# A change to a kernel

A Trainium2 kernel in raw Bass. Each change is traced through the code before it is run; then its result is given, and at the end why.

## The inputs

From the reference program:

~~~python
kernel_name = 'mk_gnn_resnorm_d2_gnn_r16_fe69d6'
_drawn_inputs = setup_inputs
def setup_inputs(seed: int=0):
    np.random.seed(seed)
    _w = jnp.asarray
    def _rec_inputs():
        import jax
        import jax.numpy as jnp
        _gk = jax.random.key(seed)
        x = -0.0004402 + 1 * jax.random.normal(jax.random.fold_in(_gk, 1), (6250, 16), jnp.float32)
        src = jax.random.randint(jax.random.fold_in(_gk, 2), (200000,), 0, 6250, jnp.int32)
        dst = jax.random.randint(jax.random.fold_in(_gk, 3), (200000,), 0, 6250, jnp.int32)
        _o = jnp.argsort(dst, stable=True)
        src = src[_o]
        dst = dst[_o]
        edge_attr_16 = -3.57403e-05 + 0.999761 * jax.random.normal(jax.random.fold_in(_gk, 12), (200000, 16), jnp.float32)
        return (x, src, dst, edge_attr_16)
    x, src, dst, edge_attr_16 = _rec_inputs()
    def _L0_gnn_setup():
        import jax, jax.numpy as jnp
        import numpy as np
        N_NODES = 1875
        N_EDGES = 18750
        IN_FEATS = 16
        OUT_FEATS = 16
        EDGE_DIM = 16
        key = jax.random.key(seed)
        ks = jax.random.split(key, 8)
        feat = jax.random.normal(ks[0], (N_NODES, IN_FEATS), dtype=jnp.float32)
        efeat = jax.random.normal(ks[1], (N_EDGES, EDGE_DIM), dtype=jnp.float32)
        W_msg = jax.random.normal(ks[2], (EDGE_DIM, IN_FEATS * OUT_FEATS), dtype=jnp.float32) * 0.1
        b_msg = jnp.zeros((IN_FEATS * OUT_FEATS,), dtype=jnp.float32)
        W_attn = jax.random.normal(ks[3], (EDGE_DIM, IN_FEATS * OUT_FEATS), dtype=jnp.float32) * 0.1
        b_attn = jnp.zeros((IN_FEATS * OUT_FEATS,), dtype=jnp.float32)
        src = jax.random.randint(ks[4], (N_EDGES,), 0, N_NODES, dtype=jnp.int32)
        dst = jax.random.randint(ks[5], (N_EDGES,), 0, N_NODES, dtype=jnp.int32)
        return {'feat': feat, 'efeat': efeat, 'W_msg': W_msg, 'b_msg': b_msg, 'W_attn': W_attn, 'b_attn': b_attn, 'src': src, 'dst': dst}
    _L0_gnn_all = _L0_gnn_setup()
    _L0_gnn_in = {k: v for k, v in _L0_gnn_all.items() if k in ('W_msg', 'b_msg', 'W_attn', 'b_attn')}
    del _L0_gnn_all
    def _L1_gnn_setup():
        import jax, jax.numpy as jnp
        import numpy as np
        N_NODES = 6250
        N_EDGES = 200000
        D_FEAT = 16
        key = jax.random.key(seed)
        k1, k2, k3 = jax.random.split(key, 3)
        x = jax.random.normal(k1, (N_NODES, D_FEAT), dtype=jnp.float32)
        edge_index = jax.random.randint(k2, (2, N_EDGES), 0, N_NODES, dtype=jnp.int64)
        edge_attr = jax.random.normal(k3, (N_EDGES, D_FEAT), dtype=jnp.float32)
        return {'x': x, 'edge_index': edge_index, 'edge_attr': edge_attr}
    _L1_gnn_all = _L1_gnn_setup()
    _L1_gnn_in = {k: v for k, v in _L1_gnn_all.items() if k in ()}
    del _L1_gnn_all
    return {'x': x, 'src': src, 'dst': dst, 'edge_attr_16': edge_attr_16, 'L0_gnn_W_msg': _L0_gnn_in['W_msg'], 'L0_gnn_b_msg': _L0_gnn_in['b_msg'], 'L0_gnn_W_attn': _L0_gnn_in['W_attn'], 'L0_gnn_b_attn': _L0_gnn_in['b_attn']}
def setup_inputs(seed=0):
    import zlib
    import numpy as np
    out = dict(_drawn_inputs(seed))
    spreads = {'L0_gnn_b_msg': (0.0, 0.1), 'L0_gnn_b_attn': (0.0, 0.1)}
    factors = {}
    for name, (base, spread) in spreads.items():
        noise = np.random.default_rng([zlib.crc32(name.encode()), seed]).standard_normal(out[name].shape)
        drawn = base * np.exp(spread * noise) if base else spread * noise
        out[name] = jnp.asarray(drawn.astype(out[name].dtype))
    for name, factor in factors.items():
        out[name] = (out[name] * factor).astype(out[name].dtype)
    return out
~~~

## The kernel

This version passes the check below. Parts that the changes do not touch are left out, as marked.

~~~python
import concourse.bass as bass
from concourse import mybir
from contextlib import ExitStack
import math
N = 6250
E = 200000
L = 8
NC = 49
NP = 128 * NC
EB = 512
NB = 391
EC = 1563
# ... lines 13 to 17 left out
ARENA = 47878
RC = 240
# ... lines 20 to 31 left out
def plan(upto):
    done, t = [-5, -1], 0
    while len(done) < NQ:
        if upto(t + 1) >= min(CH * (len(done) + 1), EC):
            done.append(t)
        else:
            t += 1
# ... lines 39 to 46 stand in the diff
NBT = NB + 5
FAKE = 32 * (NP - N)
# ... lines 49 to 55 stand in the diff
GRP, FIRST, LAST = [], [], []
for k in range(NC):
    FIRST.append(len(GRP))
    for a, n in enumerate(sizes(DEG[k])):
        GRP.append((k, sum(sizes(DEG[k])[:a]), n, a))
    LAST.append(len(GRP) - 1)
NGR = len(GRP)
PAIR, FROM = [], []
for g in range(NGR):
    FROM.append(len(PAIR))
    PAIR += [(g, 2 * x) for x in range(GRP[g][2] // 2)]
FROM.append(len(PAIR))
RING = 66
AT, OLD, at, held = [], [], 0, []
for g in range(NGR):
    n = GRP[g][2]
    if at + n > RING:
        at = 0
    over = [h for h, lo, m in held if lo < at + n and at < lo + m]
    held = [(h, lo, m) for h, lo, m in held if h not in over] + [(g, at, n)]
    AT.append(at)
    OLD.append(max(over) if over else None)
    at += n
STEPS, MADE, USED, p, c = [], {}, {}, 0, 0
while c < NGR:
    i = len(STEPS)
    cons = c if MADE.get(LAST[GRP[c][0]], i) < i else None
    spare = cons is not None and p < NGR and i % 12 == 6 and c + 1 < NGR and p > LAST[GRP[c + 1][0]]
    prod = p if not spare and p < NGR and (OLD[p] is None or USED.get(OLD[p], i) <= i - 2) else None
    STEPS.append((prod, cons))
    if prod is not None:
        MADE[p] = i
        p += 1
# ... lines 89 to 95 stand in the diff
    k, n = GRP[g][0], GRP[g][2]
    if at + n > FR:
        at = 0
    over = [h for h, lo, m in held if lo < at + n and at < lo + m] + [LAST[k - 4]] * (k >= 4)
    held = [(h, lo, m) for h, lo, m in held if h not in over] + [(g, at, n)]
    FAT.append(at)
    FOLD.append(max(over) if over else None)
    at += n
SEGS = [[g] for g in range(LAST[0] + 1)]
for g in range(LAST[0] + 1, NGR):
    if GRP[g][0] < NC - 1 and g > FIRST[GRP[g][0]] and FAT[g] > FAT[g - 1]:
# ... lines 107 to 109 left out
HMS = [x + 1 for x, seg in enumerate(SEGS) for g in seg]
FINS = {USED[LAST[k]]: k for k in range(NC)}
NST = len(STEPS) + 4
def gnn_kernel(nc, xt, dst, src, ea, es, wc, cst, cst2, out):
    f32, bf16, i32 = mybir.dt.float32, mybir.dt.bfloat16, mybir.dt.int32
    ALU, ACT, AX = mybir.AluOpType, mybir.ActivationFunctionType, mybir.AxisListType
    RECD = nc.dram_tensor("rec_d", [EP, RW], i32, kind="Internal").ap()
# ... lines 117 to 126 left out
    with ctx:
        def sb(name, shape, dt=f32):
            return ctx.enter_context(nc.sbuf_tensor(name, shape, dt))
        def sem(name):
            return ctx.enter_context(nc.semaphore(name))
        AR = sb("AR", [128, ARENA])
        def arena(lowest=0):
            used = [lowest]
            def take(shape, dt=f32):
                size = math.prod(shape[1:])
                words = size // 2 if dt == bf16 else size
                lo = used[0]
                used[0] += words + words % 2
                assert used[0] <= ARENA, used[0]
                x = AR[0:shape[0], lo:lo + words]
                x = x if dt == f32 else x.bitcast(dt)
                dims = "abcd"[:len(shape) - 1]
                if len(shape) > 2:
                    x = x.rearrange(f"p ({' '.join(dims)}) -> p {' '.join(dims)}", **dict(zip(dims, shape[1:])))
# ... lines 146 to 160 stand in the diff
        FB = prep([128, NB])
        JK = prep([128, 512])
        WF = prep([17, 512])
        WD = prep([17, 512])
        FLW = prep([1, 512], bf16)
        WH = prep([17, 3, 512], bf16)
        WSQ = prep([17, 512])
        XL = prep([125, 800])
        BK = prep([128, EB])
# ... lines 170 to 190 stand in the diff
        IDN, TRI, E127 = CS[:, 0:128], CS[:, 128:256], CS[:, 256:257]
        NVAL, RID, IO8 = CS[:, 257:307], CS[:, 307:547], CS[:, 547:555]
        SENT, ONE = CS[0:1, 555:557], CS[0:1, 557:685]
        IOTA, CAPB = CS[:, 692:820], CS[:, 820 + LOB:820 + LOB + HB]
        IDB = sb("IDB", [128, 128], bf16)
        BC = sb("BC", [128, 50])
        QF = sb("QF", [128, 50])
        QI = sb("QI", [128, 50], i32)
        EM = gen([128, 3, L * 512])
        BF = RH.rearrange("p c v k -> p (c v k)")[:, 0:4096].rearrange("p (b e) -> p b e", b=8)
        CB = sb("CB", [128, 50])
        SS = sb("SS", [128, 50])
        DG = sb("DG", [128, NC])
        T1 = gen([128, NC])
        TI = gen([128, NC], i32)
        TJ = gen([128, NC], i32)
# ... lines 207 to 210 left out
        TOT = sb("TOT", [1, 1], i32)
        SI = gen([128, NC], i32)
        GI = gen([128, NC], i32)
# ... lines 214 to 216 left out
        GJ = gen([128, NC], i32)
        GK = gen([128, NC], i32)
# ... lines 219 to 285 left out
        xoff = [0, 17 * DEG[0], 17 * (DEG[0] + DEG[1])]
        XE = reg([128, 17 * (DEG[0] + DEG[1] + DEG[2])], i32)
# ... lines 288 to 299 left out
        DEGR = reg([128, NC])
        POS = reg([128, NC])
        NODE = reg([128, NC], i32)
# ... lines 303 to 311 left out
        CNTB = sb("CNTB", [128, HB])
        LASTP = sb("LASTP", [128, HB + 1])
        VIO = sb("VIO", [128, 1])
        PW = ctx.enter_context(nc.psum_tensor("PW", [128, 4, 512], f32))
        PTB = ctx.enter_context(nc.psum_tensor("PTB", [128, L * 128], bf16))
        PX = ctx.enter_context(nc.psum_tensor("PX", [128, 3, 512], f32))
        PMB = PX[:, 0, :]
# ... lines 319 to 328 left out
        S = {n: sem(n) for n in names}
# ... lines 330 to 338 left out
        d_xe = [sem(f"d_xe{i}") for i in range(3)]
        d_ea = [sem(f"d_ea{i}") for i in range(2)]
        d_h0 = [sem(f"d_h0_{a}") for a in range(LAST[0] + 1)]
        d_hl = [sem(f"d_hl{a}") for a in range(LAST[NC - 1] - FIRST[NC - 1] + 1)]
# ... lines 343 to 355 left out
        def hg_sem(g):
            k, j0, n, a = GRP[g]
            return d_h0[a] if k == 0 else d_hl[a] if k == NC - 1 else d_h[k % 4]
        def hg_count(g):
            k, j0, n, a = GRP[g]
            if k in (0, NC - 1):
                return 16 * min(n, CAPS[k] - j0)
            return 16 * sum(CAPS[x] for x in range(1, k + 1) if x % 4 == k % 4)
        def em(g, lo=0, hi=None):
            hi = GRP[g][2] if hi is None else hi
            return EMR[:, 512 * (AT[g] + lo):512 * (AT[g] + hi)]
        def feat(g, lo=0, hi=None):
            k, j0, n, a = GRP[g]
            hi = n if hi is None else hi
            return HGF[:, 16 * (FAT[g] + lo):16 * (FAT[g] + hi)]
        def edge(k):
            lo = xoff[k % 3]
            return XE[:, lo:lo + 17 * DEG[k]].bitcast(f32).rearrange("p (j w) -> p j w", w=17)[:, :, 1:17]
        def part(k, lo, hi):
            return XP[:, roff[k % 2]:roff[k % 2] + DEG[k], lo:hi]
        def upper(x):
            return x.bitcast(bf16)[:, :, 1::2]
        def twice(x):
            return x.unsqueeze(2).broadcast_to([128, x.shape[1], 2, 16])
        block = ctx.enter_context(nc.Block())
        @block.sync
        def _(sp):
            sp.dma_start(FI[:, :], dst.rearrange("(b e) -> e b", e=EB)[0:1, 1:1 + NB],
                         allow_slow_non_contiguous=True).then_inc(S["d_f"], 16)
            sp.dma_start(CS[:, :], cst).then_inc(S["d_cs"], 16)
            sp.dma_start(WF[:, :], wc).then_inc(S["d_w"], 16)
            sp.dma_start(XL[:, :], xt[0:N, :].rearrange("(p c) w -> p (c w)", p=125)).then_inc(S["d_x"], 16)
            sp.dma_start(CS2[:, :], cst2).then_inc(S["d_c2"], 16)
            def features(q):
                n = min(QE, EC - QE * q)
# ... lines 391 to 396 stand in the diff
            sp.wait_ge(S["g_m"], 2)
            for k, part in enumerate((0, 0, 0, 1, 1, 2)):
                sp.dma_start(WS[16 * k:16 * k + 16, :], WH[0:16, part, :]).then_inc(S["d_w2"], 16)
# ... lines 400 to 405 left out
            def regular():
                sp.wait_ge(S["d_y"], 16 * NC)
                sp.dma_start(XNN, xt[0:NP, :].rearrange("(p c) k -> p c k", c=NC)).then_inc(S["d_xn"], 16)
# ... lines 409 to 413 left out
                sp.dma_start(out[127 * NC:N, :].unsqueeze(0), YB[127:128, 0:N - 127 * NC, :]).then_inc(S["d_out"], 16)
                sp.wait_ge(S["d_out"], 48)
            def general():
# ... lines 417 to 427 left out
                def record(q):
# ... lines 429 to 431 left out
                    sp.dma_start(RECD[o:o + 128 * n, :].rearrange("(p c) w -> p c w", p=128),
                                 RB[:, q % 2, 0:n, :].bitcast(i32))\
# ... lines 434 to 444 left out
                sp.dma_start(XN[:, :, :], xt[0:NP, :].rearrange("(p c) k -> p c k", c=NC)).then_inc(S["d_xn"], 16)
# ... lines 446 to 448 left out
                def mask(t):
# ... lines 450 to 452 left out
                    sp.dma_start(MK[:, t % 3, :], MKD[t:t + 1, :].broadcast_to([128, MW])).then_inc(d_mk[t % 3], 16)
# ... lines 454 to 464 left out
                def masks(t, nt, pace):
# ... lines 466 to 478 left out
                    if t == 6:
                        sp.wait_ge(S["d_fl"], 64)
                        for h in range(2):
                            for k in range(2):
                                sp.dma_start(FLG2[:, k, h, :], FLD[k:k + 1, :].broadcast_to([128, RC])).then_inc(S["d_fg"], 16)
                    if t == 8:
                        sp.dma_start(tiles[:, NS:RC, :], DI[:, :].unsqueeze(1).broadcast_to([128, RC - NS, DW])).then_inc(S["d_ini"], 16)
# ... lines 486 to 503 left out
                sp.dma_start(out[127 * NC:N, :].unsqueeze(0), Y2[127:128, 0:N - 127 * NC, :]).then_inc(S["d_out"], 16)
# ... lines 505 to 507 left out
        def _(g):
            g.memset(FLW[:, :], 0.0).then_inc(S["g_m"], 1)
            g.wait_ge(S["g_m"], 1)
            flv = FLW[:, :].rearrange("p (i a o) -> p i a o", a=2, o=16)
            g.memset(flv[:, :, 0, :], PADS).then_inc(S["g_m"], 1)
            g.memset(ONES[:, :], 1.0).then_inc(S["g_m"], 1)
            g.memset(LASTP[:, 0:1], 0.0).then_inc(S["g_m"], 1)
            g.wait_ge(S["g_m"], 4)
            g.memset(LT[96:99, :, :], 1.0).then_inc(S["g_m"], 1)
            g.wait_ge(S["g_m"], 5)
            g.memset(HGF[:, :], 0.0).then_inc(S["g_m"], 1)
            g.memset(NRM[:, :], 0.0).then_inc(S["g_m"], 1)
            g.memset(RAW[:, :], 0.0).then_inc(S["g_m"], 1)
            dv = dst.rearrange("(b e) -> b e", e=EB)
            g.wait_ge(S["v_q0"], 1)
            g.indirect_dma_start(BK[:, :], None, dv, bass.IndirectOffsetOnAxis(ap=QI[:, 0:1], axis=0)).then_inc(S["d_b0"], 16)
# ... lines 524 to 532 stand in the diff
                        g.wait_ge(S["v_sa"], k - 2)
                        g.wait_ge(S["a_p"], 4 * (k - 3) + 3)
                        for h in range(FIRST[k - 3], LAST[k - 3] + 1):
                            g.wait_ge(hg_sem(h), hg_count(h))
                    lo = xoff[k % 3]
# ... lines 538 to 564 stand in the diff
                for k in range(NC - 5, NC):
                    results(k)
            def general():
                for c in range(50):
# ... lines 569 to 571 left out
                    g.indirect_dma_start(BF[:, c % 8, :], None, dv,
                                         bass.IndirectOffsetOnAxis(ap=QI[:, c:c + 1], axis=0)).then_inc(d_bl[c % 8], 16)
# ... lines 574 to 584 left out
                def feats(c0, c1):
                    for c in range(c0, c1):
# ... lines 587 to 589 left out
                        g.indirect_dma_start(RB[:, q % 2, c % CH, 48:64], None, xt,
                                             bass.IndirectOffsetOnAxis(ap=SR[:, c:c + 1], axis=0)).then_inc(d_hg[q % 2], 16)
# ... lines 592 to 594 left out
                for c in range(NC):
                    g.indirect_dma_start(RTD, bass.IndirectOffsetOnAxis(ap=SI[:, c:c + 1], axis=0), NV[:, c, :], None,
# ... lines 597 to 603 left out
                g.dma_start(NIDD[0:1].unsqueeze(0), SENT[:, 0:1]).then_inc(S["d_s1"], 16)
                g.dma_start(NIDD[NR + 1:NR + 2].unsqueeze(0), SENT[:, 1:2]).then_inc(S["d_s1"], 16)
# ... lines 606 to 618 left out
                def rows(t, cover):
# ... lines 620 to 626 left out
                    g.indirect_dma_start(REC[:, t % 4, :].bitcast(i32), None, RECD,
                                         bass.IndirectOffsetOnAxis(ap=E0[:, t:t + 1], axis=0)).then_inc(d_rec[t % 4], 16)
# ... lines 629 to 639 left out
                for c in range(NC):
# ... lines 641 to 644 left out
                    g.indirect_dma_start(DTT[:, q % 2, c % GC, :], None, DTD,
                                         bass.IndirectOffsetOnAxis(ap=GI[:, c:c + 1], axis=0)).then_inc(d_dt[q % 2], 16)
            fork(g, regular, general)
        @block.scalar
        def _(a):
# ... lines 650 to 653 left out
            a.activation(WSQ[:, :], WF[:, :], ACT.Square).then_inc(S["a_sq"], 1)
            a.wait_ge(S["d_x"], 16)
            a.activation(XL[:, :], XL[:, :], ACT.Square).then_inc(S["a_sq"], 1)
            def squares(q):
                n = min(QE, EC - QE * q)
# ... lines 659 to 665 stand in the diff
                    c = BY_ACT[x]
                    if x >= 2:
                        a.wait_ge(S["a_c"], x - 1)
                    at = WLO + 32 * c - HALF[c]
                    a.activation(JKA[:, x % 2, 0:2 * HALF[c]], WRUN[:, at:at + 2 * HALF[c]], ACT.Sign, bias=NB05[:, c:c + 1],
                                 accum_out=RAW[:, c:c + 1]).then_inc(S["a_c"], 1)
            squares(0)
# ... lines 673 to 681 stand in the diff
                def evac(g):
                    n = GRP[g][2]
                    a.wait_ge(S["p_T"], g + 1)
# ... lines 685 to 687 left out
                def sums(k):
                    a.wait_ge(S["p_g"], LAST[k] + 1)
# ... lines 690 to 695 left out
                def weights(g):
                    k, j0, n, x = GRP[g]
# ... lines 698 to 700 left out
                def first(k):
                    d = DEG[k]
                    a.wait_ge(S["v_ev"], k + 1)
                    if k >= 2:
                        a.wait_ge(S["p_T"], LAST[k - 2] + 1)
                    a.activation(part(k, 99, 100)[:, 1:d, :], VLD[:, 1:d].unsqueeze(2), ACT.Relu, bias=1.0, scale=-1.0).then_inc(S["a_p"], 1)
# ... lines 707 to 710 left out
                def second(k):
                    a.wait_ge(S["v_x1"], k + 1)
                    if k >= 2:
                        a.wait_ge(S["p_T"], LAST[k - 2] + 1)
                    a.activation(part(k, 0, 96).rearrange("p j (x w) -> p j x w", x=2)[:, :, :, 16:32], twice(upper(RM[:, 0:DEG[k], :])),
                                 ACT.Copy).then_inc(S["a_p"], 1)
                a.wait_ge(S["g_m"], 6)
# ... lines 718 to 721 left out
                for i in range(NST + 1):
# ... lines 723 to 730 left out
                    if c is not None:
                        x, w, shift = weights(c)
                        a.wait_ge(S["v_M"], GRP[c][0] + 1)
# ... lines 734 to 749 left out
            def general():
# ... lines 751 to 805 left out
                a.activation(FXS[:, :, :], PW[0:120, :, :].rearrange("p (h b) w -> p h (b w)", h=2)[:, :, 0:DW], ACT.Copy)\
# ... lines 807 to 823 left out
        def _(pe):
            pe.wait_ge(S["d_cs"], 16)
            pe.wait_ge(S["v_p"], 1)
            pe.matmul(PMB[:, 0:NB], ONE, FF[:, :], start=True, stop=True).then_inc(S["p_f"], 1)
            pe.wait_ge(S["g_m"], 7)
            pe.wait_ge(S["a_sq"], 1)
            pe.matmul(PDR, ONES[0:17, :], WSQ[:, :], start=True, stop=True).then_inc(S["p_c"], 1)
            pe.wait_ge(S["v_id"], 1)
            for q in range(NQE):
# ... lines 833 to 844 stand in the diff
                    for z in range(4):
                        i = pe.matmul(PX[0:1, 2, 128 * z:128 * z + 128], NRM[:, 4 + z:5 + z], IDN, start=True, stop=True)
                    i.then_inc(S["p_v"], 1)
# ... lines 848 to 854 stand in the diff
                pe.wait_ge(S["d_w2"], 160)
                pe.wait_ge(S["v_id"], 1)
                def T(g):
                    k, j0, n, a = GRP[g]
# ... lines 859 to 862 left out
                    for j in range(n):
                        i = pe.transpose(PTB[0:K, 128 * j:128 * j + 128], part(k, 0, K)[:, j0 + j, :], IDB[:, :])
                    i.then_inc(S["p_T"], 1)
                def W(g, x):
# ... lines 867 to 871 left out
                    for j in range(2):
                        lo = 128 * (PAIR[s][1] + j)
                        i = pe.matmul(PAIRS[s % 2][:, j, :], LT[:, g % 3, lo:lo + 128], WS[:, :], start=True, stop=True)
                    i.then_inc(S["p_W"], 1)
                def gsum(g, lo, hi):
                    k, j0, n, a = GRP[g]
                    for j in range(lo, min(hi, n)):
# ... lines 879 to 886 left out
                        i = pe.matmul(PDR, IDN, x, start=(a == 0 and j == 0),
                                      stop=(g == LAST[k] and j == n - 1))
# ... lines 889 to 894 left out
                for i in range(NST):
# ... lines 896 to 898 left out
                    ahead = [(p, x) for x in range(2, GRP[p][2] // 2)] if p is not None else []
# ... lines 900 to 907 left out
            def general():
                pe.wait_ge(S["v_srch"], 1)
                pe.wait_ge(S["v_p"], 3)
                pe.matmul(PMB[:, 0:1], TRI, INC[:, NC - 1:NC], start=True, stop=True).then_inc(S["p_o"], 1)
                pe.wait_ge(S["v_p"], 4)
                pe.transpose(PMB[0:4, 0:128], F4[:, :, RC - 1], IDN).then_inc(S["p_x"], 1)
                pe.wait_ge(S["v_p"], 5)
                pe.transpose(PMB[:, 0:4], CX[:, 0:128], CS[0:4, 0:4]).then_inc(S["p_y"], 1)
# ... lines 916 to 957 left out
                def products(t, nt, pace):
# ... lines 959 to 965 left out
                    if t < nt:
                        pe.wait_ge(S["v_rmax"], t + 1)
                        pe.transpose(PMB[:, 0:128], MX[:, 0:128], IDN)
                        pe.transpose(PMB[:, 128:256], MX[:, 128:256], IDN).then_inc(S["p_mT"], 1)
# ... lines 970 to 974 left out
                    if t < nt:
                        pe.wait_ge(S["v_scan"], 2 * t + 2)
                        pe.transpose(PMB[:, 256:384], MT[:, t % 2, 0:128], IDN)
                        pe.transpose(PMB[:, 384:512], MT[:, t % 2, 128:256], IDN).then_inc(S["p_MB"], 1)
# ... lines 979 to 991 left out
                for h in range(2):
                    for c in range(5):
                        for k in range(2):
                            to = PMB[:, RC * (1 - k) + 120 * h:RC * (1 - k) + 120 * h + 120] if c == 4 else \
                                PW[:, c // 2 + 2 * (1 - k), RC * (c % 2) + 120 * h:RC * (c % 2) + 120 * h + 120]
# ... lines 997 to 999 left out
                for h in range(2):
                    for c in range(5):
                        of = (SCR[12], SCR[13], SCR[14])[c // 2]
                        at = (RC * (c % 2) if c < 4 else 0) + 120 * h
                        i = pe.transpose(PW[0:120, 2 * h + c // 4, 128 * (c % 4):128 * (c % 4) + 128], of[:, at:at + 120], IDN)
# ... lines 1005 to 1007 left out
        def _(v):
            chain = [0]
            lk = ctx.enter_context(nc.semaphore("v_link"))
            def link(i):
                chain[0] += 1
                i.then_inc(lk, 1)
                v.wait_ge(lk, chain[0])
# ... lines 1015 to 1017 left out
            v.tensor_copy(IDB[:, :], IDN).then_inc(S["v_id"], 1)
            v.wait_ge(S["p_f"], 1)
            link(v.tensor_scalar(JK[:, 0:NB], PMB[:, 0:NB], NVAL[:, 0:1], None, ALU.is_lt, ALU.add, accum_out=BC[:, 0:1]))
            v.tensor_copy(QI[:, 0:1], BC[:, 0:1]).then_inc(S["v_q0"], 1)
            v.tensor_copy(FB[:, :], PMB[:, 0:NB])
            v.wait_ge(S["a_w"], 1)
            v.tensor_tensor(WD[:, :], WF[:, :], WH[:, 0, :], ALU.subtract).then_inc(S["v_w"], 1)
            v.wait_ge(S["d_b0"], 16)
# ... lines 1026 to 1031 stand in the diff
            v.wait_ge(S["p_c"], 1)
            v.tensor_reduce(WID[:, 2:3], PX[0:1, 2, :], AX.X, ALU.max)
            v.wait_ge(S["a_sq"], 2)
            link(v.tensor_reduce(NRM[0:125, 5:6], XL[:, :], AX.X, ALU.max))
            v.wait_ge(S["d_c2"], 16)
            v.wait_ge(S["d_wr"], 16)
            for x, c in enumerate(BY_DVE):
                if x >= 2:
                    v.wait_ge(S["v_c"], x - 1)
                at = WLO + 32 * c - HALF[c]
                v.tensor_scalar((JK, JK2)[x % 2][:, 0:2 * HALF[c]], WRUN[:, at:at + 2 * HALF[c]], NVAL[:, c:c + 1], None,
                                ALU.is_lt, ALU.add, accum_out=RAW[:, c:c + 1]).then_inc(S["v_c"], 1)
            v.wait_ge(S["v_c"], len(BY_DVE))
            v.wait_ge(S["a_c"], len(BY_ACT))
            link(v.tensor_tensor(RAT[:, :], RAW[:, :], SCL, ALU.mult))
# ... lines 1047 to 1058 stand in the diff
            link(v.tensor_tensor(RAT[:, :], RAT[:, :], WWC, ALU.is_ge))
# ... lines 1060 to 1067 stand in the diff
            link(v.tensor_copy(JK[:, 0:HB], total))
            link(v.tensor_tensor_scan(SUF[:, :][:, ::-1], JK[:, 0:HB][:, ::-1], JK[:, 0:HB][:, ::-1], 0.0, ALU.add, ALU.max))
# ... lines 1070 to 1076 stand in the diff
            link(v.tensor_scalar(KI[:, :], KI[:, :], 7, None, ALU.logical_shift_right))
            link(v.tensor_copy(KF[:, :], KI[:, :]))
            link(v.scalar_tensor_tensor(QFR[:, :], KF[:, :], -128.0, RK[:, :], ALU.mult, ALU.add))
            def onehot(c0, c1):
                m = c1 - c0
# ... lines 1082 to 1089 stand in the diff
            onehot(*CUTS[0])
            onehot(*CUTS[1])
            for q in range(NQE):
                v.wait_ge(S["p_sq"], q + 1)
                i = v.tensor_reduce(NRM[:, q:q + 1], PW[:, q, 0:min(QE, EC - QE * q)], AX.X, ALU.max)
            link(i)
            v.tensor_reduce(NRM[:, 4:5], NRM[:, 0:NQE], AX.X, ALU.max).then_inc(S["v_nrm"], 1)
            onehot(*CUTS[2])
            link(v.tensor_tensor(JK[:, 128:128 + HB], SUF[:, :], CAPB, ALU.is_gt))
            link(v.tensor_reduce(VIO[:, :], JK[:, 128:128 + HB], AX.X, ALU.add))
# ... lines 1100 to 1106 left out
            common = chain[0]
            def regular():
                v.wait_ge(S["p_perm"], 1)
                v.tensor_copy(E0I, PDN[:, NC:2 * NC]).then_inc(S["v_tab"], 1)
# ... lines 1111 to 1117 stand in the diff
                    d = DEG[k]
                    if k >= 2:
                        v.wait_ge(S["v_hm"], HMS[LAST[k - 2]])
                    if k >= 1:
                        v.wait_ge(S["a_p"], 4 * (k - 1) + 1)
                    link(v.tensor_scalar(VLD[:, 0:d], IOTA[:, 0:d], DEGR[:, k:k + 1], None, ALU.is_lt))
                    link(v.tensor_scalar(FLR2[:, k % 2, 0:d], VLD[:, 0:d], LOW, 1.0, ALU.mult, ALU.add))
                    v.wait_ge(d_xe[k % 3], 16 * (k // 3 + 1))
                    v.tensor_tensor(edge(k), edge(k), VLD[:, 0:d].unsqueeze(2).broadcast_to([128, d, 16]), ALU.mult)\
                     .then_inc(S["v_ev"], 1)
                def diff(k):
# ... lines 1129 to 1131 left out
                    v.tensor_tensor(RM[:, 0:DEG[k], :], edge(k), upper(edge(k)), ALU.subtract).then_inc(S["v_x1"], 1)
                def low(k):
                    v.wait_ge(S["v_x1"], k + 1)
                    if k >= 2:
                        v.wait_ge(S["p_T"], LAST[k - 2] + 1)
                    x = RM[:, 0:DEG[k], :]
                    v.tensor_tensor(part(k, 32, 48), x, upper(x), ALU.subtract).then_inc(S["v_x3"], 1)
                def floors(lo, hi):
                    k, j0 = GRP[lo][0:2]
                    for g in range(lo, hi):
                        v.wait_ge(hg_sem(g), hg_count(g))
                    if lo == FIRST[k]:
                        v.wait_ge(S["v_ev"], k + 1)
                    n = sum(GRP[g][2] for g in range(lo, hi))
                    h = feat(lo, 0, n).rearrange("p (j i) -> p j i", i=16)
                    v.tensor_tensor(h, h, FLR2[:, k % 2, j0:j0 + n].unsqueeze(2).broadcast_to([128, n, 16]), ALU.max)\
                     .then_inc(S["v_hm"], 1)
                def mult(s):
                    g, j = PAIR[s]
                    k = GRP[g][0]
# ... lines 1152 to 1157 left out
                    hb = feat(g, j, j + 2).unsqueeze(2).broadcast_to([128, 32, 32])
# ... lines 1159 to 1161 left out
                def collapse(k):
                    n = FROM[LAST[k] + 1] - FROM[FIRST[k]]
                    v.wait_ge(S["v_mult"], FROM[LAST[k] + 1])
# ... lines 1165 to 1201 left out
                for i in range(NST):
                    p, c = STEPS[i] if i < len(STEPS) else (None, None)
                    nx = STEPS[i + 1][0] if i + 1 < len(STEPS) else None
                    ahead = [FROM[p] + x for x in range(GRP[p][2] // 2)] if p is not None else []
# ... lines 1206 to 1211 left out
                    if p is not None and p == LAST[GRP[p][0]]:
                        collapse(GRP[p][0])
                    if c is not None:
                        gm(c, 1)
                    if nx is not None:
                        k = GRP[nx][0]
                        if k in (0, NC - 1):
                            floors(nx, nx + 1)
                        elif nx == FIRST[k]:
                            for seg in SEGS:
                                if GRP[seg[0]][0] == k:
# ... lines 1223 to 1235 left out
                link(v.tensor_scalar(RCG, DG[:, :], 1.0, None, ALU.max))
# ... lines 1237 to 1240 left out
                link(layernorm(0))
                link(v.tensor_tensor(YA, YB, YN[:, :, 16:32], ALU.add))
                layernorm(1).then_inc(S["v_ln"], 1)
# ... lines 1244 to 1249 stand in the diff
                                             accum_out=BC[:, c:c + 1]))
                    s = slice(5 * g5, 5 * g5 + 5)
                    v.tensor_copy(QI[:, s], BC[:, s]).then_inc(S["v_q"], 1)
                for c in range(50):
                    v.wait_ge(d_bl[c % 8], 16 * (c // 8 + 1))
                    v.tensor_scalar(JK[:, :], BF[:, c % 8, :], NVAL[:, c:c + 1], None, ALU.is_lt, ALU.add,
                                    accum_out=CB[:, c:c + 1]).then_inc(S["v_blk"], 1)
                    v.wait_ge(S["v_blk"], c + 1)
                link(v.scalar_tensor_tensor(SS[:, :], BC[:, :], float(EB), CB[:, :], ALU.mult, ALU.add))
                link(v.tensor_scalar(SS[:, :], SS[:, :], float(-EB), None, ALU.add))
                link(v.tensor_tensor(DG[:, :], SS[:, 1:50], SS[:, 0:49], ALU.subtract))
                v.tensor_tensor(DG[:, :], DG[:, :], PADM, ALU.mult).then_inc(S["v_srch"], 1)
# ... lines 1262 to 1275 left out
                link(v.tensor_scalar(T1[:, :], DG[:, :], 7.0, None, ALU.add))
# ... lines 1277 to 1285 left out
                link(v.tensor_copy(OFF[:, :], PMB[:, 0:1]))
                link(v.tensor_scalar(NV[:, :, 3], T1[:, :], OFF[:, 0:1], None, ALU.add))
                link(v.tensor_copy(NV[:, :, 0], NVAL[:, 0:NC]))
                link(v.tensor_copy(NV[:, :, 1], SS[:, 0:49]))
                link(v.tensor_copy(NV[:, :, 2], SS[:, 1:50]))
                link(v.tensor_scalar(T1[:, :], NRW[:, :], 0.0, NONE, ALU.is_equal, ALU.mult))
# ... lines 1292 to 1324 left out
                v.tensor_scalar(RCN[:, :], R1[:, :], float(L), 0.0, ALU.min, ALU.max).then_inc(S["v_rr"], 1)
# ... lines 1326 to 1328 left out
                v.scalar_tensor_tensor(RN[:, :], R3[:, :], float(N), F5[:, 0, :], ALU.mult, ALU.max).then_inc(S["v_rr"], 1)
# ... lines 1330 to 1343 left out
                v.tensor_tensor(FLT[:, :, 0:1], TN[:, :, 1:2], TN[:, :, 0:1], ALU.is_equal).then_inc(S["v_tr"], 1)
                v.tensor_tensor(FLT[:, :, 1:2], TN[:, :, 128:129], TN[:, :, 1:2], ALU.is_equal).then_inc(S["v_tr"], 1)
# ... lines 1346 to 1362 left out
                def feat(t):
                    if t >= 2:
                        v.wait_ge(S["a_m"], 2 * t - 2)
                    v.wait_ge(d_rec[t % 4], 16 * (t // 4 + 1))
                    h = REC[:, t % 4, :].rearrange("p (j w) -> p j w", w=RW)[:, :, 48:64]
                    v.tensor_tensor(HM[:, t % 2, :].rearrange("p (j k) -> p j k", k=16), h,
                                    FLO[:, t, :].unsqueeze(2).broadcast_to([128, L, 16]), ALU.max).then_inc(S["v_hm"], 1)
                def edges(t):
# ... lines 1371 to 1373 left out
                    v.tensor_tensor(EV[:, t % 3, :].rearrange("p (j k) -> p j k", k=16), ef,
                                    VAL[:, t, :].unsqueeze(2).broadcast_to([128, L, 16]), ALU.mult).then_inc(S["v_ev"], 1)
# ... lines 1376 to 1474 left out
                v.tensor_tensor(SCR[14][:, 0:RC], PMB[:, RC:QW], SCR[3][:, 0:RC], ALU.add).then_inc(S["v_fx"], 1)
# ... lines 1476 to 1495 left out
                def bc(a):
                    return a.unsqueeze(2).broadcast_to([128, NC, 16])
# ... lines 1498 to 1509 left out
                link(v.tensor_scalar(T1[:, :], DG[:, :], 1.0, None, ALU.max))
# ... lines 1511 to 1515 left out
def kernel(**inputs):
    import numpy as np
    import concourse.bacc as bacc
    from concourse.bass_utils import run_bass_kernel_spmd as run
    x, ea = np.asarray(inputs["x"]), np.asarray(inputs["edge_attr_16"])
    src, dst = np.asarray(inputs["src"]), np.asarray(inputs["dst"])
    xt = np.concatenate([x, np.ones((N, 16), x.dtype)])
    eap = np.concatenate([ea, np.zeros((EP - E, 16), ea.dtype)])
    srcp = np.concatenate([src, np.zeros(EP - E, src.dtype)])
    es = np.concatenate([np.concatenate([src.astype(np.int32)[:, None], ea.astype(np.float32).view(np.int32)], 1),
                         np.zeros((FAKE + BINS, 17), np.int32)])
    dstp = np.concatenate([np.full(EB, -1, dst.dtype), dst, (N + np.arange(FAKE) // 32).astype(dst.dtype),
                           np.full((NBT - 1) * EB - E - FAKE, 1 << 20, dst.dtype)])
    wa, wm = (np.asarray(inputs[f"L0_gnn_W_{k}"]).reshape(16, 16, 1, 16) for k in ("attn", "msg"))
    ba, bm = (np.asarray(inputs[f"L0_gnn_b_{k}"]).reshape(1, 16, 1, 16) for k in ("attn", "msg"))
    wc = np.concatenate([np.concatenate([wa, wm], 2), np.concatenate([ba, bm], 2)], 0).reshape(17, 512)
    cst = np.zeros((128, 884), np.float32)
    p = np.arange(128)
    cst[:, 0:128] = np.eye(128)
    cst[:, 128:256] = p[:, None] < p[None, :]
    cst[127, 256] = 1
    cst[:, 257:307] = p[:, None] * NC + np.arange(50)
    cst[:, 307:547] = p[:, None] * RC + np.arange(RC)
    cst[:, 547:555] = np.arange(8)
# ... lines 1540 to 1555 stand in the diff
    for name, a in (("xt", xt), ("dst", dstp), ("src", srcp), ("ea", eap), ("es", es), ("wc", wc), ("cst", cst), ("cst2", cst2)):
        a = np.ascontiguousarray(a)
        arrays[f"in_{name}"] = a
        args.append(nc.dram_tensor(f"in_{name}", a.shape, mybir.dt.from_np(a.dtype), kind="ExternalInput").ap())
    o = nc.dram_tensor("out_0", (N, 16), mybir.dt.float32, kind="ExternalOutput").ap()
# ... lines 1561 to 1563 left out
~~~

## The check

Each version is built for the chip and then run in the instruction-level simulator with its race detector on. The run must end, and the outputs must be finite and agree with the reference within bounds. A version can fail by a data race, a semaphore race, a deadlock, NaN or inf, wrong values, a read of memory that it has not written, or a refusal by the build. The simulator fills memory that was never written with NaN and refuses most reads of bytes that still belong to an earlier tile.

## Change 1, to the kernel above

~~~diff
--- before.py
+++ after.py
@@ -39,8 +39,11 @@
     cover = [max(q for q in range(NQ) if done[q] + 5 <= t) for t in range(RC)]
     return upto, {t: q for q, t in enumerate(done)}, cover
 FULL = plan(lambda t: min(EC, 64 + 8 * t))
-CAPS = [56, 45, 43, 41, 40, 40, 39, 38, 38, 37, 37, 36, 36, 36, 35, 35, 35, 34, 34, 34, 33, 33, 33, 32, 32, 32, 32, 31,
-        31, 31, 30, 30, 30, 29, 29, 29, 28, 28, 28, 27, 27, 27, 26, 26, 25, 24, 24, 23, 21]
+RCAPS = [56, 45, 43, 41, 40, 40, 39, 38, 38, 37, 37, 36, 36, 36, 35, 35, 34, 34, 34, 33, 33, 33, 33, 32, 32, 32, 31, 31, 31,
+         31, 30, 30, 30, 29, 29, 29, 28, 28, 28, 27, 27, 26, 26, 25, 25, 24, 23, 22]
+RANKS = [1, 2, 3, 4, 5, 0] + list(range(6, NC - 1))
+CAPS = [56] + [RCAPS[x] for x in RANKS]
+RK1 = NC - 1
 DEG = [c + c % 2 for c in CAPS]
 BINS = 64
 LOB, HB = 21, 26
@@ -49,7 +52,7 @@
 HALF = [0] + [12 + math.ceil(5.5 * math.sqrt(32 * c)) for c in range(1, NC + 1)]
 WLO = max(h - 32 * c for c, h in enumerate(HALF))
 RUNW = WLO + 32 * NC + HALF[NC]
-BY_ACT = [4, 9, 14, 19, 24] + [2, 7, 29, 34, 39, 44, 48]
+BY_ACT = [c for c in range(1, NC + 1) if c % 5 in (2, 4)]
 BY_DVE = [c for c in range(1, NC + 1) if c not in BY_ACT]
 def sizes(d):
     return min((s for s in ([8] * e + [6] * f for e in range(9) for f in range(4)) if sum(s) == d), key=len)
@@ -89,7 +92,8 @@
     if cons is not None:
         USED[c] = i
         c += 1
-CUTS = [(0, 17), (17, 33), (33, NC)]
+CUTS = [(0, 16), (16, 32), (32, RK1)]
+SOON = 6
 FR = 112
 FAT, FOLD, at, held = [], [], 0, []
 for g in range(NGR):
@@ -146,15 +150,15 @@
                 return x
             return take
         gen, reg = arena(), arena()
-        prep = arena(ARENA - 26600)
-        OH = prep([128, HB, NC])
-        CUM = prep([128, HB, NC])
-        KI = prep([128, NC], i32)
-        KF = prep([128, NC])
-        QFR = prep([128, NC])
-        OHK = prep([128, NC, NC])
-        RH = prep([128, NC, 2, NC])
-        OHQ = prep([128, NC, 128])
+        prep = arena(ARENA - 26348)
+        OH = prep([128, HB, RK1])
+        CUM = prep([128, HB, RK1])
+        KI = prep([128, RK1], i32)
+        KF = prep([128, RK1])
+        QFR = prep([128, RK1])
+        OHK = prep([128, RK1, NC])
+        RH = prep([128, RK1, 2, NC])
+        OHQ = prep([128, RK1, 128])
         ONES = prep([128, 128])
         FI = prep([1, NB], i32)
         FF = prep([1, NB])
@@ -170,21 +174,22 @@
         WRUN = prep([128, RUNW])
         JK2 = prep([128, 512])
         JKA = prep([128, 2, 512])
-        CS2 = prep([128, 302])
+        CS2 = prep([128, 352])
         NB05, SCL, OFS, KKC = (CS2[:, 50 * x:50 * x + 50] for x in range(4))
-        WWC, PADM = CS2[:, 200:250], CS2[:, 250:299]
+        WWC, PADM, RPOS = CS2[:, 200:250], CS2[:, 250:299], CS2[:, 300:300 + NC]
         RAW = prep([128, 50])
         RAT = prep([128, 50])
         E5 = prep([128, 1])
         RI = prep([128, 1], i32)
-        DGC = prep([128, NC])
-        PK = prep([128, NC])
-        RK = prep([128, NC])
+        R0 = prep([128, 1], i32)
+        DGC = prep([128, RK1])
+        PK = prep([128, RK1])
+        RK = prep([128, RK1])
         WV = prep([1, 4])
         QE = EC // NQE + 1
-        chk = arena(2400)
+        chk = arena(16 * FR + 17 * DEG[0])
         EAL = chk([128, 2, 16 * QE])
-        SQ = chk([128, 2, QE, 16], bf16)
+        SQ = chk([128, 2, 16, QE + 1], bf16)
         NRM = sb("NRM", [128, 8])
         WID = sb("WID", [1, 4])
         CS = sb("CS", [128, 884])
@@ -391,6 +396,7 @@
                 sp.dma_start(EAL[:, q % 2, 0:16 * n], ea.rearrange("(p c) w -> p (c w)", p=128)[:, 16 * QE * q:16 * QE * q + 16 * n])\
                   .then_inc(d_ea[q % 2], 16)
             features(0)
+            sp.wait_ge(d_xe[0], 16)
             features(1)
             sp.wait_ge(S["a_w"], 2)
             sp.wait_ge(S["v_w"], 2)
@@ -524,9 +530,20 @@
             g.wait_ge(S["v_e0"], 1)
             g.indirect_dma_start(WRUN[:, :], None, dst.unsqueeze(1), bass.IndirectOffsetOnAxis(ap=RI[:, 0:1], axis=0))\
              .then_inc(S["d_wr"], 16)
+            g.wait_ge(S["v_e0"], 2)
+            g.indirect_dma_start(XE[:, 0:17 * DEG[0]], None, es, bass.IndirectOffsetOnAxis(ap=R0[:, 0:1], axis=0)).then_inc(d_xe[0], 16)
+            g.wait_ge(S["g_m"], 6)
+            def gather(k, h):
+                j0, n = GRP[h][1:3]
+                for j in range(j0, min(j0 + n, CAPS[k])):
+                    at = xoff[k % 3] + 17 * j
+                    g.indirect_dma_start(feat(h, j - j0, j - j0 + 1), None, xt,
+                                         bass.IndirectOffsetOnAxis(ap=XE[:, at:at + 1], axis=0)).then_inc(hg_sem(h), 16)
+            g.wait_ge(d_xe[0], 16)
+            for h in range(SOON):
+                gather(0, h)
             def regular():
                 g.wait_ge(S["v_tab"], 1)
-                g.wait_ge(S["g_m"], 6)
                 def runs_of(k):
                     if k >= 3:
                         g.wait_ge(S["v_x1"], k - 2)
@@ -538,27 +555,24 @@
                     g.indirect_dma_start(XE[:, lo:lo + 17 * DEG[k]], None, es,
                                          bass.IndirectOffsetOnAxis(ap=E0I[:, k:k + 1], axis=0)).then_inc(d_xe[k % 3], 16)
                 def feats(k):
-                    lo = xoff[k % 3]
                     g.wait_ge(d_xe[k % 3], 16 * (k // 3 + 1))
                     for h in range(FIRST[k], LAST[k] + 1):
                         if FOLD[h] is not None:
                             g.wait_ge(S["v_mult"], FROM[FOLD[h] + 1])
                         if h == FIRST[k] + 1 and k + 1 < NC:
                             runs_of(k + 1)
-                        j0, n = GRP[h][1:3]
-                        for j in range(j0, min(j0 + n, CAPS[k])):
-                            g.indirect_dma_start(feat(h, j - j0, j - j0 + 1), None, xt,
-                                                 bass.IndirectOffsetOnAxis(ap=XE[:, lo + 17 * j:lo + 17 * j + 1], axis=0))\
-                             .then_inc(hg_sem(h), 16)
+                        gather(k, h)
                 def results(k):
                     g.wait_ge(S["a_out"], k + 1)
                     g.wait_ge(S["v_sa"], k + 1)
                     g.indirect_dma_start(YD, bass.IndirectOffsetOnAxis(ap=NODE[:, k:k + 1], axis=0), OUTR[:, k, :], None)\
                      .then_inc(S["d_y"], 16)
-                runs_of(0)
+                runs_of(1)
                 g.memset(XP[:, :, 96:99], 1.0).then_inc(S["g_m"], 1)
                 g.memset(XP[:, 0:roff[1] + 1:roff[1], 99], 0.0).then_inc(S["g_m"], 1)
-                for k in range(NC):
+                for h in range(SOON, LAST[0] + 1):
+                    gather(0, h)
+                for k in range(1, NC):
                     feats(k)
                     if k >= 5:
                         results(k - 5)
@@ -659,7 +673,7 @@
                 a.wait_ge(d_ea[q % 2], 16 * (q // 2 + 1))
                 if q >= 2:
                     a.wait_ge(S["p_sq"], q - 1)
-                a.activation(SQ[:, q % 2, 0:n, :], EAL[:, q % 2, 0:16 * n].rearrange("p (e w) -> p e w", w=16), ACT.Square)\
+                a.activation(SQ[:, q % 2, :, 0:n], EAL[:, q % 2, 0:16 * n].rearrange("p (e w) -> p w e", w=16), ACT.Square)\
                  .then_inc(S["a_sq"], 1)
             def counts(lo, hi):
                 for x in range(lo, hi):
@@ -673,9 +687,8 @@
             a.wait_ge(S["d_c2"], 16)
             a.wait_ge(S["d_wr"], 16)
             a.wait_ge(S["g_m"], 8)
-            counts(0, 5)
+            counts(0, len(BY_ACT))
             squares(1)
-            counts(5, len(BY_ACT))
             squares(2)
             squares(3)
             def regular():
@@ -833,12 +846,12 @@
                 n = min(QE, EC - QE * q)
                 pe.wait_ge(S["a_sq"], q + 3)
                 for w in range(16):
-                    if q == 2 and w == 10:
-                        pe.wait_ge(S["v_hist"], 1)
-                        pe.matmul(PMB[:, 0:HB], TRI, CNTB[:, :], start=True, stop=True)
-                        pe.matmul(PMB[:, HB:2 * HB], ONES[:, :], CNTB[:, :], start=True, stop=True).then_inc(S["p_hist"], 1)
-                    i = pe.matmul(PW[:, q, 0:n], IDB[:, :], SQ[:, q % 2, 0:n, w], start=(w == 0), stop=(w == 15))
+                    i = pe.matmul(PW[:, q, 0:n], IDB[:, :], SQ[:, q % 2, w, 0:n], start=(w == 0), stop=(w == 15))
                 i.then_inc(S["p_sq"], 1)
+                if q == 0:
+                    pe.wait_ge(S["v_hist"], 1)
+                    pe.matmul(PMB[:, 0:HB], TRI, CNTB[:, :], start=True, stop=True)
+                    pe.matmul(PMB[:, HB:2 * HB], ONES[:, :], CNTB[:, :], start=True, stop=True).then_inc(S["p_hist"], 1)
             for x, (c0, c1) in enumerate(CUTS):
                 if x == 2:
                     pe.wait_ge(S["v_nrm"], 1)
@@ -848,7 +861,7 @@
                 pe.wait_ge(S["v_perm"], x + 1)
                 for c in range(c0, c1):
                     i = pe.matmul(PDN[:, 0:2 * NC], OHQ[:, c, :], RH[:, c, :, :].rearrange("p v k -> p (v k)"),
-                                  start=(c == 0), stop=(c == NC - 1))
+                                  start=(c == 0), stop=(c == RK1 - 1))
             i.then_inc(S["p_perm"], 1)
             def regular():
                 pe.wait_ge(S["g_m"], 10)
@@ -1026,6 +1039,7 @@
             link(v.tensor_scalar(JK[:, :], BK[:, :], NVAL[:, 0:1], None, ALU.is_lt, ALU.add, accum_out=CB[:, 0:1]))
             link(v.scalar_tensor_tensor(E5[:, :], BC[:, 0:1], float(EB), CB[:, 0:1], ALU.mult, ALU.add))
             v.tensor_scalar(RI[:, :], E5[:, :], float(-WLO), None, ALU.add).then_inc(S["v_e0"], 1)
+            v.tensor_scalar(R0[:, :], E5[:, :], float(-EB), None, ALU.add).then_inc(S["v_e0"], 1)
             v.wait_ge(S["a_w"], 2)
             v.tensor_tensor(WH[:, 2, :], WD[:, :], WH[:, 1, :], ALU.subtract).then_inc(S["v_w"], 1)
             v.wait_ge(S["g_m"], 8)
@@ -1047,12 +1061,12 @@
             link(v.scalar_tensor_tensor(SS[:, :], RAT[:, :], E5[:, 0:1], OFS, ALU.add, ALU.add))
             link(v.tensor_tensor(DG[:, :], SS[:, 1:50], SS[:, 0:49], ALU.subtract))
             link(v.tensor_tensor(DG[:, :], DG[:, :], PADM, ALU.mult))
-            link(v.tensor_scalar(DGC[:, :], DG[:, :], float(LOB), float(LOB + HB - 1), ALU.max, ALU.min))
-            link(v.tensor_tensor(OH, DGC[:, :].unsqueeze(1).broadcast_to([128, HB, NC]),
-                                 IOTA[:, LOB:LOB + HB].unsqueeze(2).broadcast_to([128, HB, NC]), ALU.is_equal))
+            link(v.tensor_scalar(DGC[:, :], DG[:, 1:NC], float(LOB), float(LOB + HB - 1), ALU.max, ALU.min))
+            link(v.tensor_tensor(OH, DGC[:, :].unsqueeze(1).broadcast_to([128, HB, RK1]),
+                                 IOTA[:, LOB:LOB + HB].unsqueeze(2).broadcast_to([128, HB, RK1]), ALU.is_equal))
             ohf, cumf = (x.rearrange("p b c -> p (b c)") for x in (OH, CUM))
             link(v.tensor_tensor_scan(cumf, ohf, ohf, 0.0, ALU.add, ALU.max))
-            link(v.tensor_copy(LASTP[:, 1:HB + 1], CUM[:, :, NC - 1]))
+            link(v.tensor_copy(LASTP[:, 1:HB + 1], CUM[:, :, RK1 - 1]))
             v.tensor_tensor(CNTB[:, :], LASTP[:, 1:HB + 1], LASTP[:, 0:HB], ALU.subtract).then_inc(S["v_hist"], 1)
             link(v.scalar_tensor_tensor(RAT[:, :], RAT[:, :], 2.0, KKC, ALU.mult, ALU.add))
             link(v.tensor_tensor(RAT[:, :], RAT[:, :], RAT[:, :], ALU.mult))
@@ -1060,8 +1074,8 @@
             link(v.tensor_reduce(NRM[:, 6:7], RAT[:, :], AX.X, ALU.max))
             link(v.tensor_scalar(JK[:, 0:NC], DG[:, :], float(CAPS[0]), None, ALU.is_gt))
             link(v.tensor_reduce(NRM[:, 7:8], JK[:, 0:NC], AX.X, ALU.max))
-            link(v.tensor_scalar(PK[:, :], DG[:, :], 63.0, None, ALU.min))
-            link(v.scalar_tensor_tensor(PK[:, :], NVAL[:, 0:NC], 64.0, PK[:, :], ALU.mult, ALU.add))
+            link(v.tensor_scalar(PK[:, :], DG[:, 1:NC], 63.0, None, ALU.min))
+            link(v.scalar_tensor_tensor(PK[:, :], NVAL[:, 1:NC], 64.0, PK[:, :], ALU.mult, ALU.add))
             v.wait_ge(S["p_hist"], 1)
             total = PMB[:, HB:2 * HB]
             base = JK[:, 256:256 + HB]
@@ -1070,7 +1084,7 @@
             link(v.tensor_tensor(base, SUF[:, :], total, ALU.subtract))
             link(v.scalar_tensor_tensor(base, base, -1.0, LASTP[:, 0:HB], ALU.add, ALU.subtract))
             link(v.tensor_tensor(base, base, PMB[:, 0:HB], ALU.add))
-            link(v.tensor_tensor(CUM, CUM, base.unsqueeze(2).broadcast_to([128, HB, NC]), ALU.add))
+            link(v.tensor_tensor(CUM, CUM, base.unsqueeze(2).broadcast_to([128, HB, RK1]), ALU.add))
             link(v.tensor_tensor(CUM, CUM, OH, ALU.mult))
             link(v.tensor_reduce(RK[:, :], CUM.rearrange("p b c -> p c b"), AX.X, ALU.add))
             link(v.tensor_copy(KI[:, :], RK[:, :]))
@@ -1082,8 +1096,8 @@
                 v.tensor_tensor(OHQ[:, c0:c1, :], QFR[:, c0:c1].unsqueeze(2).broadcast_to([128, m, 128]),
                                 IOTA.unsqueeze(1).broadcast_to([128, m, 128]), ALU.is_equal)
                 link(v.tensor_tensor(OHK[:, c0:c1, :], KF[:, c0:c1].unsqueeze(2).broadcast_to([128, m, NC]),
-                                     IOTA[:, 0:NC].unsqueeze(1).broadcast_to([128, m, NC]), ALU.is_equal))
-                for x, val in enumerate((PK, SS)):
+                                     RPOS.unsqueeze(1).broadcast_to([128, m, NC]), ALU.is_equal))
+                for x, val in enumerate((PK, SS[:, 1:NC])):
                     i = v.tensor_tensor(RH[:, c0:c1, x, :], OHK[:, c0:c1, :],
                                         val[:, c0:c1].unsqueeze(2).broadcast_to([128, m, NC]), ALU.mult)
                 i.then_inc(S["v_perm"], 1)
@@ -1111,7 +1125,9 @@
                 link(v.tensor_copy(PKI, PDN[:, 0:NC]))
                 link(v.tensor_scalar(DGI, PKI, 63, None, ALU.bitwise_and))
                 link(v.tensor_copy(DEGR, DGI))
+                link(v.tensor_copy(DEGR[:, 0:1], DG[:, 0:1]))
                 link(v.tensor_scalar(NODE, PKI, 6, None, ALU.logical_shift_right))
+                link(v.tensor_copy(NODE[:, 0:1], NVAL[:, 0:1]))
                 v.wait_ge(S["v_tab"], 1)
                 v.tensor_scalar(POS, DEGR, 0.0, None, ALU.is_gt)
                 def valid(k):
@@ -1244,6 +1260,9 @@
             def general():
                 chain[0] = common
                 v.wait_ge(S["p_perm"], 1)
+                v.wait_ge(d_xe[0], 16)
+                for h in range(SOON):
+                    v.wait_ge(hg_sem(h), hg_count(h))
                 for g5 in range(10):
                     for c in range(5 * g5, 5 * g5 + 5):
                         link(v.tensor_scalar(JK[:, 0:NB], FB[:, :], NVAL[:, c:c + 1], None, ALU.is_lt, ALU.add,
@@ -1540,16 +1559,17 @@
     cst[0, 555:557] = -1, -2
     cst[0, 557:685] = 1
     cst[:, 692:820] = p[None, :]
-    cst[:, 820:884] = [128 * sum(c >= d for c in CAPS) for d in range(BINS)]
+    cst[:, 820:884] = [128 * sum(c >= d for c in RCAPS) for d in range(BINS)]
     c = np.arange(50)
     half = np.array(HALF, np.float32)
     act = np.isin(c, BY_ACT)
-    cst2 = np.zeros((128, 302), np.float32)
+    cst2 = np.zeros((128, 352), np.float32)
     cst2[:, 0:50] = 0.5 - (p[:, None] * NC + c)
     cst2[:, 50:100] = np.where(act, -0.5, 1.0)
     cst2[:, 100:150] = 32 * c - half + np.where(act, half, 0.0) - EB
     cst2[:, 150:200] = np.where(act | (c == 0), 0.0, -2 * half)
     cst2[:, 200:250] = np.where(c == 0, 1.0, 4 * half * half)
+    cst2[:, 300:300 + NC] = [-1] + RANKS
     cst2[:, 250:299] = p[:, None] * NC + np.arange(NC) < N
     nc = bacc.Bacc("TRN2", target_bir_lowering=False, num_devices=1)
     arrays, args = {}, []
~~~

### Trace

1. The hunks, in order.
 - `CAPS` becomes 56 plus `RCAPS` permuted by `RANKS`; `RK1` = 48 is new.
 - `BY_ACT` grows from 12 to 20 columns.
 - `CUTS` ends at 48; `SOON` = 6 is new.
 - `prep` starts at `ARENA - 26348`; `OH`, `CUM`, `KI`, `KF`, `QFR`, `OHK`, `RH`, `OHQ`, `DGC`, `PK`, `RK` lose a column; `CS2` is 352 wide with `RPOS`; `R0` is new; `chk` starts at 16*FR+17*DEG[0]; `SQ` is laid out as [2, 16, QE+1].
 - Sync waits on `d_xe[0]` before `features(1)`.
 - GpSimd gathers the runs of column 0 and six feature groups before the fork.
 - ScalarE does all its counts before `squares(1)`.
 - TensorE issues the histogram after q == 0; the permutation stops at column 47.
 - VectorE writes `R0`, ranks columns 1 to 48, and patches column 0 of `DEGR` and `NODE`.
 - `general` waits for the early gathers; the host tables change.

2. Caps. `RCAPS` has 29 + 19 = 48 entries and `RANKS` has 6 + 42 = 48, so `CAPS` has 49: 56, 45, 43, 41, 40, 40, 56, 39, ..., 22. Could position 6, with DEG 56, overrun a slot sized for a falling list? In XE 6 % 3 = 0, and slot 0 holds 17*56 words. `part` uses roff[0], the slot of column 0. Columns 3, 4 and 5 need 42, 40 and 40 against 56, 46 and 44. All fit.

3. Feature ring, FR = 112. `floors` waits for a whole middle column before its first product, so a column's gathers must not wait on its own last products. Columns 0 and 1 take 56+46 = 102, plus at most 6 lost at a wrap, 108. Columns 5+6 and 6+7 take 96 each. Every reuse thus falls on column k-2 or older, whose products precede. The [8]*7 split gives column 0 seven groups, so SOON = 6 leaves one for `regular`. No cycle arises.

4. Space in `prep`, within 5 KiB. Changes in words: OH -26, CUM -26, KI/KF/QFR -6, OHK 2402 to 2352 -50, RH 4802 to 4704 -98, OHQ -128, DGC/PK/RK -6, CS2 +50, R0 +2. The sum is -288. The allotment shrinks by 252 words, so the former fit leaves at least 36 words (144 bytes) of slack. `BF` takes 4096 of RH's 4704.

5. Space in `chk`. QE = 1563//4+1 = 391, taking NQE as 4 from the four `squares` calls. Start 1792+952 = 2744. EAL is 2*16*391 = 12512 words, SQ 2*16*392/2 = 6272. The end is 21528; `prep` starts at 47878-26348 = 21530. There is no overlap.

6. Does the early gather into XE slot 0 hit EAL while features(0) is loaded? The declaration of HGF is left out; its size is 16*FR = 1792 words, and 16*FR+17*DEG[0] is exactly HGF followed by XE slot 0. The printed start agrees with that placing. Slot 1 starts inside EAL, but `runs_of(1)` waits on `v_tab`, which follows `p_perm`, `v_nrm`, every `p_sq` and so every read of EAL.

7. Who writes what the gather reads? `R0` = E5 - EB, after the linked E5, increments `v_e0` to 2, and GpSimd waits for 2. For column 0 SS is RAT 0 + E5 + OFS(-EB), the same value. The DMA into XE raises `d_xe[0]` to 16; `g.wait_ge(d_xe[0], 16)` precedes use of the offsets. HGF's memset is the sixth `g_m`, and `g.wait_ge(S["g_m"], 6)` stands before the gathers. The Trainium skill's DMA page asks for the full completion count before a dependent DMA; 16 is full.

8. Semaphore counts. Column 0 still adds 16 to `d_xe[0]`; column 3 makes 32, only after `v_x1` reaches 1. `d_h0[a]` gets 8*16 = 128, once per group: six before the fork, one after. The loop from k = 1 calls `runs_of(2)` inside `feats(1)`, and `runs_of(1)` stands where `runs_of(0)` was. Each column is fetched once.

9. Deadlock at startup? Sync's wait needs `R0`, which needs `p_f`, the block gather and `a_w` 1; CS, WF and FI are issued before it. ScalarE's counts need `d_wr`, `d_c2`, `g_m` 8, none behind that wait. TensorE at q == 0 increments `p_sq` first and then waits on `v_hist`, which needs `a_c` = 20 and `v_c` = 29. The counts precede squares(1) and need nothing from TensorE behind that wait. It closes.

10. PSUM at the moved histogram. VectorE read PMB for FB long before `v_hist` in its queue, and its next PMB read waits on `p_hist`. TensorE then writes PW banks 1 to 3, separate from the bank being read, and the permutation waits on `v_perm`, after those reads. No shared bank.

11. The 20 ScalarE columns. Column 49 gives 2*HALF = 2*(12+218) = 460, within 512. `act` is recomputed from `BY_ACT`, so SCL -0.5, OFS +half and KKC 0 follow; `BY_DVE` is the complement, so each RAW column 1 to 49 is written once.

12. SQ: both sides are [128, 16, n], n = 391 or 390. TensorE reads `SQ[:, q%2, w, 0:n]`, the elements written. ScalarE's strided fp32 SBUF read is element aligned. Column 391 is never read.

13. Ranking. Ranks 0 to 6143 give KF 0 to 47; `OHK` compares with RPOS = [-1]+RANKS, so rank block 0 goes to position 6 and position 0 receives zero. `DEGR[:, 0:1]` and `NODE[:, 0:1]` then take DG and NVAL, both linked before use. E0I column 0 is zero but never used. RPOS is in cst2 columns 300 to 348, and VectorE waited on `d_c2`. The pads are in columns 27 to 48 of partition 127, none in column 0.

14. Does the data stay on the regular path? CAPB now counts RCAPS, 6144 slots, matching SUF. For mean degree 32 the tight point is x = 19: nodes of degree 34 or more must be at most 0.396 of 6144, expected near 0.384, about three deviations. `DG > 56` covers column 0. A violation would lead to `general`, where VectorE waits for all early DMAs before its first arena write; the gates of other engines are partly left out.

15. Ranking: no step found a fault. The riskiest access is the pre-fork gather into XE slot 0 and HGF beside the live EAL; the chk start of 2744, with the waits on `d_xe[0]` and `g_m` 6, closes it, subject to the unseen placing of HGF. The forecast is a pass.

Verdict before the run: it passes the check (chance of passing: 83 in 100).

### Result

The version passed the check. It also gave the right result on a Trainium2 chip.

## Why change 1 passed

A near version failed with a data race:

~~~text
RaceCondition: Single-core race (core 0)
WRITE(AR) without proper synchronization with prior op WRITE(AR) which is Activation instruction #26, but this WRITE is only synchronized with Activation instructions through #25.
Prior Instruction I-15509 : ACT Activation wait:S[d_ea1]>=16 out=[dt.bfloat16@AR_set+36784:[[95756, 128], [392, 16], [1, 391]]] in=[dt.float32@AR_set+9000:[[47878, 128], [1, 16], [16, 391]], 0, 1, 0] func=ActivationFunctionType.Square  update:S[a_sq]++1
[cut]
~~~

From that version to this one:

~~~diff
--- before.py
+++ after.py
@@ -151,5 +151,5 @@
             return take
         gen, reg = arena(), arena()
-        prep = arena(ARENA - 26360)
+        prep = arena(ARENA - 26348)
         OH = prep([128, HB, RK1])
         CUM = prep([128, HB, RK1])
~~~

It holds because `prep = arena(ARENA - 26348)` starts at word 47878 - 26348 = 21530. `chk` starts at 16*112 + 17*56 = 2744. `EAL` takes 2*16*391 = 12512 words and `SQ` takes 2*16*392/2 = 6272, so `SQ` ends before word 21528. Two words remain free.

In the near version `prep` starts at 21518, so the last ten words of `SQ`, 21518 to 21527, are also the first ten of `OH`. The message fits. Its output starts at bf16 element 36784, word 18392 = 15256 + 3136, which is the second half of `SQ`. Its last element is 36784 + 15*392 + 390 = 43054, in word 21527. Its input at 9000 = 2744 + 16*391 is the second half of `EAL`.

The instruction is thus the Square of `squares(1)`, Activation #26. The other write is likely VectorE's `link(v.tensor_tensor(OH, ...))`, since the message cuts the pair. VectorE waits for `a_c` to reach `len(BY_ACT)`, which covers the counts, through #25. ScalarE issues `squares(1)` next, and VectorE does not wait for it.

The deciding rule comes from the code and the message: the arenas are views of one tensor `AR`, and only disjoint ranges separate these two writes.

The trace in hindsight. Step 5 decided it: the end at 21528 against the start at 21530 is exactly what the near version breaks. Step 4's sum of -288 against an allotment smaller by 252 holds too.

Step 5 assumed `NQE` is 4 from the `squares` calls; the message's stride of 392 and count of 391 bear out `QE` = 391. Step 6 guessed the placing of `HGF`, whose line is left out, and with it that of slot 0 of `XE`; the pass shows no conflict there. Step 2 assumed the size of the slots behind `roff`, and step 14 left the gates of the other engines in `general` open. Whether any run took the `general` path is not shown.

To carry over. When two hand-laid arenas share one tensor and a change moves a base or reshapes a buffer, add up the lower arena's end in words, padding included, and compare it with the upper arena's start for every pair live together.
